# A change to a kernel

A Trainium2 kernel in raw Bass. Each change is traced through the code before it is run; then its result is given, and at the end why.

## The inputs

The reference program's inputs, by name, type and shape:

~~~text
x: float32 [16, 256, 512]
ctx_1024: float32 [16, 256, 512]
L0_attn_norm_w: float32 [512]
L0_attn_Wq: float32 [512, 512]
L0_attn_Wk: float32 [512, 512]
L0_attn_Wv: float32 [512, 512]
L0_attn_Wbeta: float32 [8, 512]
L0_attn_bbeta: float32 [8]
L0_attn_Wig: float32 [8, 512]
L0_attn_big: float32 [8]
L0_attn_Wog: float32 [8, 512]
L0_attn_bog: float32 [8]
L0_attn_Wout: float32 [512, 512]
L0_attn_bout: float32 [512]
L0_ffn_gamma: float32 [512]
L0_ffn_beta: float32 [512]
L0_ffn_gate_w: float32 [8, 512]
L0_ffn_w1: float32 [8, 512, 2048]
L0_ffn_b1: float32 [8, 2048]
L0_ffn_w2: float32 [8, 2048, 512]
L0_ffn_b2: float32 [8, 512]
~~~

## The kernel

This version passes the check below. Parts that the changes do not touch are left out, as marked.

~~~python
import math
from contextlib import ExitStack
import numpy as np
import concourse.bass as bass
from concourse import mybir
F32 = mybir.dt.float32
F32R = mybir.dt.float32r
ALU = mybir.AluOpType
ACT = mybir.ActivationFunctionType
P = 128
B, L, D = 16, 256, 512
NH, DH = 8, 64
HALF = DH // 2
NT = L // P
KC = D // P
WARM_UP = 13
E, F = 8, 2048
NM = 4
# ... lines 19 to 21 left out
SLAB = F // SC
# ... lines 23 to 25 left out
DW = P + L
RMS_EPS, LN_EPS = 1e-6, 1e-5
DECAY, THETA = 0.9, 10000.0
SBUF_FROM = 16512
class Step:
    def __init__(self, n, i=None, stride=1):
        self.n, self.i, self.stride = n, i, stride
    def __add__(self, k):
        return Step(self.n + k, self.i, self.stride)
    def __sub__(self, k):
        return self + (-k)
    def within(self, count):
        return 0 <= self.n < count
    def after(self, per, done=0):
        at = self.n * per + done
        return at if self.i is None else self.i * (self.stride * per) + at
    def pair(self, per, done=0):
        at = self.n // 2 * per + done
        return at if self.i is None else self.i * per + at
    @property
    def index(self):
        return self.after(1)
    @property
    def odd(self):
        return self.n % 2
# ... lines 51 to 59 left out
def layer_program(nc, scope, x, xT, ctx_in, norm_w, wT, wgT, bg, woutT, bout, gamma, beta, w1, b1, w2, b2,
# ... lines 61 to 66 left out
    T = NM * P
    home, top = {}, [SBUF_FROM]
    def sb(name, shape, dt=F32):
        home[name] = top[0]
        top[0] += -(-math.prod(shape[1:]) * 4 // 32) * 32
        return over(name, shape, dt, home[name])
    def over(name, shape, dt, at):
        return nc.alloc_sbuf_tensor_at(name, shape, dt, offset=at)
    def bank(name, cols=512):
# ... lines 76 to 84 left out
    bout_all = sb("bout_all", [P, 1, D])
# ... lines 86 to 95 left out
    xb = [xb_both[:, p * NT:(p + 1) * NT, :] for p in range(2)]
# ... lines 97 to 103 left out
    f_all = sb("f_all", [P, NH, DW])
    decays = sb("decays", [P, NH, DW])
    rot = sb("rot", [P, 2 * NT, 2 * D])
    rot_a, rot_b = [rot[:, j, :] for j in range(NT)], [rot[:, NT + j, :] for j in range(NT)]
    v_sb = [sb(f"v{p}", [P, NT, D]) for p in range(2)]
    qkT = sb("qkT", [P, 2, KC, L])
    qT, kT = qkT[:, 0], qkT[:, 1]
    probs = sb("probs", [P, 4, DW])
    yT_hi = sb("yT_hi", [P, KC, L], F32R)
    yT_lo = sb("yT_lo", [P, KC, L], F32R)
    ctx_parts = sb("ctx_parts", [P, 2 * NT, D], F32R)
    ctx_hi, ctx_lo = ctx_parts[:, 0:NT, :], ctx_parts[:, NT:2 * NT, :]
    res = sb("res", [P, NT, D])
# ... lines 117 to 139 left out
    turn = [bank(f"turn{n}") for n in range(2)]
    qk_ps = bank("qk_ps", 1024)
    v_ps = bank("v_ps")
    s_ps = bank("s_ps")
    y_ps = bank("y_ps")
    gate_ps = bank("gate_ps")
# ... lines 146 to 150 left out
    sumsq_done, rms_pre, rms_done = sem("sumsq_done"), sem("rms_pre"), sem("rms_done")
    rms_stored, rms_in, rope_scaled = sem("rms_stored"), sem("rms_in"), sem("rope_scaled")
    xb_done, xT_in = sem("xb_done"), sem("xT_in")
# ... lines 154 to 156 left out
    gates_turned, gates_tok = sem("gates_turned"), sem("gates_tok")
    f_stored, f_in, f_cleared, decay_done = sem("f_stored"), sem("f_in"), sem("f_cleared"), sem("decay_done")
    v_mm, qk_mm, v_done, rope_done = sem("v_mm"), sem("qk_mm"), sem("v_done"), sem("rope_done")
    rot_done, qo_done = sem("rot_done"), sem("qo_done")
    qk_turned, qkT_done = sem("qk_turned"), sem("qkT_done")
    s_mm, probs_done = sem("s_mm"), sem("probs_done")
    y_mm, y_hi_done, y_lo_done = sem("y_mm"), sem("y_hi_done"), sem("y_lo_done")
    out_mm, res_done, stats_done = sem("out_mm"), sem("res_done"), sem("stats_done")
# ... lines 165 to 168 left out
    ctx_hi_done, ctx_lo_done, mem_grown = sem("ctx_hi_done"), sem("ctx_lo_done"), sem("mem_grown")
    u_done, stats2_done, x2_done, x2_stored = sem("u_done"), sem("stats2_done"), sem("x2_done"), sem("x2_stored")
    CONSTS = 7
    W_GATES = KC
# ... lines 173 to 185 stand in the diff
        with eng.Fori(0, (B - 4) // 2) as i:
            for n in (2, 3):
                body(Step(n, i, 2))
        for n in range(B - 2, B + 2):
            body(Step(n))
# ... lines 191 to 198 left out
    e_minus_half = sb("minus_half_b", [P, NM])
    e_ln_eps = sb("ln_eps_b", [P, NM])
    gamma_sb = sb("gamma_sb", [P, KC])
    beta_sb = sb("beta_sb", [P, KC])
    b1_cols = sb("b1_cols", [P, E * FC])
    def later(name, at, cols=SLAB, k=KC, dt=F32R):
# ... lines 205 to 219 stand in the diff
    w2_hi = [later("w2_hi0", home["wqkv_hi"] + 2 * half), later("w2_hi1", home["wout_hi"])]
    w2_lo = [later("w2_lo0", home["wqkv_lo"] + 2 * half), later("w2_lo1", home["wout_lo"])]
    e_stats = [sb(f"stats_b{n}", [P, NM, 6]) for n in range(2)]
    e_mean_var = [sb(f"mean_var_b{n}", [P, NM, 2]) for n in range(2)]
# ... lines 224 to 230 stand in the diff
    w2_in = [sem(f"w2_in{s}") for s in range(2)]
    w1_hi_done, w1_lo_done = sem("w1_hi_done"), sem("w1_lo_done")
# ... lines 233 to 241 left out
    xnT_hi_done, xnT_lo_done = sem("xnT_hi_done"), sem("xnT_lo_done")
# ... lines 243 to 246 left out
    def late(e, c):
        return e.i is None and e.n == E - 1 and c >= FC - CS
# ... lines 249 to 254 left out
    with nc.Block() as block:
        @block.sync
        def _(sp):
            def load_x(b):
                if b.n >= 2:
                    sp.wait_ge(xb_done, (b - 2).after(1, 1))
                sp.dma_start(x_sb[b.odd][:], x[b.index].rearrange("(j p) d -> p j d", p=P)).then_inc(x_in[b.odd], 16)
# ... lines 262 to 268 left out
            for g in range(3):
                sp.dma_start(wg_raw[:, :, g * NH:(g + 1) * NH], wgT[g].rearrange("(k p) n -> p k n", p=P)).then_inc(const_in, 16)
                sp.dma_start(gate_bias[g * NH:(g + 1) * NH, :], bg[g].rearrange("(n a) -> n a", a=1)).then_inc(const_in, 16)
# ... lines 272 to 298 left out
            def body(b):
                if (b + 1).within(B):
                    spread_rms(b + 1)
                if (b + 2).within(B):
                    load_x(b + 2)
                    load_xT(b + 2)
                if b.within(B):
                    if b.n >= 2:
                        sp.wait_ge(u_done, (b - 2).after(NT, NT))
                    sp.dma_start(c_sb[b.odd][:], ctx_in[b.index].rearrange("(j p) d -> p j d", p=P)).then_inc(ctx_loaded[b.odd], 16)
                if (b - 2).within(B):
                    sp.wait_ge(x2_done, (b - 2).after(NT, NT))
                    two = (b - 2).index * NT
                    sp.dma_start(x2_dram[bass.ds(two, NT)].rearrange("j p d -> p j d"), res[:]).then_inc(x2_stored, 16)
                if (b + 1).within(B):
                    spread_f(b + 1)
# ... lines 315 to 322 left out
            def load_w1(e, s):
                sp.dma_start(w1_raw[s % 2][:], w1[e.index].rearrange("(k p) f -> p k f", p=P)[:, :, s * SLAB:(s + 1) * SLAB])\
                    .then_inc(w1_in[s % 2], 16)
            def load_w2(e, s):
                sp.dma_start(w2_raw[s % 2][:], w2[e.index].rearrange("(s c p) d -> s p c d", p=P, c=CS)[s])\
                    .then_inc(w2_in[s % 2], 16)
            def load_tokens(e):
                sp.dma_start(x2[:], x2_view[e.index]).then_inc(x2_in, 16)
            def load_b2(e):
                sp.dma_start(b2_all[:, 0, :], b2[e.index].partition_broadcast(P)).then_inc(b2_in, 16)
            def store(e):
                sp.wait_ge(out_done, e.after(NM, NM))
# ... lines 335 to 346 left out
            for n in range(0, 2):
                body(Step(n))
            with sp.Fori(0, (B - 4) // 2) as i:
# ... lines 350 to 373 stand in the diff
                expert(Step(0, i), True)
            expert(Step(E - 1), False)
            last = Step(E - 1)
            for m in range(NM):
                sp.wait_ge(out_done, last.after(NM, m + 1))
                sp.dma_start(out_view[last.index, :, m, :], e_res[:, m, :]).then_inc(out_stored, 16)
            sp.wait_ge(out_stored, 16 * (E - 1 + NM))
        @block.scalar
        def _(act):
            def square_x(b):
                act.wait_ge(x_in[b.odd], b.pair(16, 16))
                if b.n >= 1:
                    act.wait_ge(rms_pre, (b - 1).after(1, 1))
                    act.wait_ge(sumsq_done, (b - 1).after(NT, NT))
                for j in range(NT):
                    if j >= 1:
                        act.wait_ge(sumsq_done, b.after(NT, j))
                    act.activation(squares[:], x_sb[b.odd][:, j, :], ACT.Square, scale=float(D) ** -0.5,
                                   accum_out=sumsq[:, j:j + 1]).then_inc(sumsq_done, 1)
            def x_high(b):
                act.wait_ge(xT_in, b.after(16, 16))
                if b.n >= 2:
                    act.wait_ge(qk_mm, (b - 2).after(NT, NT))
                act.activation(xT_hi[b.odd], xT_raw[:], ACT.Copy).then_inc(xT_hi_done, 1)
            def scale_rope(b):
# ... lines 399 to 403 left out
                for j in range(NT):
                    act.activation(rope_x[:, j, :], rope_sb[:, j, :], ACT.Copy,
                                   scale=rms[:, b.odd, j:j + 1]).then_inc(rope_scaled, 1)
# ... lines 407 to 431 left out
            def gate(b):
                act.wait_ge(gates_summed, b.after(1, 1))
                if b.n >= 1:
                    act.wait_ge(f_stored, (b - 1).after(16, 16))
                    act.wait_ge(decay_done, (b - 1).after(NH, NH))
                    act.wait_ge(gates_turned, (b - 1).after(1, 1))
                act.activation(gates[:], gates_sum[:], ACT.Sigmoid, bias=gate_bias[:]).then_inc(gates_done, 1)
            def keep_qkT(b, j):
                if b.n == 0 and j == 0:
                    act.wait_ge(w_lo, W_OUT)
                if b.n >= 1 and j == 0:
                    act.wait_ge(s_mm, (b - 1).after(NH, NH))
                for n, dst in enumerate((qT, kT)):
                    act.wait_ge(qk_turned, b.after(2 * NT, 2 * j + n + 1))
                    act.activation(dst[:, :, j * P:(j + 1) * P], turn[n][:].rearrange("p (k t) -> p k t", k=KC),
                                   ACT.Copy).then_inc(qkT_done, 1)
            def square_ctx(b):
                act.wait_ge(ctx_loaded[b.odd], b.pair(16, 16))
# ... lines 450 to 455 left out
                act.activation(ctx_hi, c_sb[b.odd][:], ACT.Copy).then_inc(ctx_hi_done, 1)
            def grow_memory(b):
                for j in range(NT):
# ... lines 459 to 461 left out
                    act.activation(c_sb[b.odd][:, j, :], memory(b)[j], ACT.Identity, bias=one[:],
                                   scale=grow[:, j:j + 1]).then_inc(mem_grown, 1)
            def scale_x2(b):
                act.wait_ge(shift_done, b.after(1, 1))
                for j in range(NT):
                    act.activation(res[:, j, :], res[:, j, :], ACT.Identity, bias=shift[:, j:j + 1],
                                   scale=rstd[:, j:j + 1]).then_inc(x2_done, 1)
            def body(b):
                if (b - 1).within(B) and b.n <= B - 1:
                    keep_qkT(b - 1, 1)
                if (b + 1).within(B) and b.n >= 0:
                    x_high(b + 1)
# ... lines 474 to 494 stand in the diff
                    keep_qkT(b, 0)
                if (b + 1).within(B):
                    gate_low(b + 1)
                    gate(b + 1)
                if b.n == -1:
                    scale_rope(b + 1)
                    for n in (0, 1):
# ... lines 502 to 511 stand in the diff
                    scale_rope(b + 1)
            def split_w1(e, s):
                e, s = slab(e, s)
                act.wait_ge(w1_in[s % 2], e.after(16 * SC // 2, 16 * (s // 2 + 1)))
                if e.i is None and e.n == 0 and s < 2:
                    act.wait_ge(qk_mm, NT * B)
                else:
                    act.wait_ge(up_mm, e.after(FC, CS * (s - 1)))
                act.activation(w1_hi[s % 2][:], w1_raw[s % 2][:], ACT.Copy).then_inc(w1_hi_done, 1)
            def split_w2(e, s):
                e, s = slab(e, s)
                act.wait_ge(w2_in[s % 2], e.after(16 * SC // 2, 16 * (s // 2 + 1)))
                if e.i is None and e.n == 0 and s < 2:
                    if s == 1:
                        act.wait_ge(out_mm, NT * B)
                else:
                    act.wait_ge(down_mm, e.after(FC, CS * (s - 1)))
                act.activation(w2_hi[s % 2][:], w2_raw[s % 2][:], ACT.Copy).then_inc(w2_hi_done, 1)
            def token_high(e, k):
                act.wait_ge(xn_turned, e.after(KC, k + 1))
                act.activation(turn[k % 2][:], turn[k % 2][:], ACT.Identity, bias=beta_sb[:, k:k + 1],
                               scale=gamma_sb[:, k:k + 1]).then_inc(xnT_done, 1)
                act.wait_ge(xnT_done, e.after(KC, k + 1))
                act.activation(xnT_hi[e.odd][:, k, :], turn[k % 2][:], ACT.Copy).then_inc(xnT_hi_done, 1)
            def expert_normalize(e, n):
                src, dst = ((x2, xn), (e_res, e_res))[n]
                act.wait_ge(e_shift_done[n], e.after(1, 1))
# ... lines 539 to 545 stand in the diff
            def gelu(e, c):
                act.wait_ge(up_mm, e.after(FC, c + 1))
                act.activation(up_ps[c % 2][:], up_ps[c % 2][:], ACT.Gelu,
# ... lines 549 to 556 stand in the diff
                    if c % CS == 1 and (more or c // CS + 1 < SC):
                        split_w2(e, c // CS + 1)
                    if c == 3 and e.n >= 1:
                        expert_normalize(e - 1, 1)
                    if c == 9 and more:
                        expert_normalize(e + 1, 0)
# ... lines 563 to 567 left out
        def _(pool):
# ... lines 569 to 586 left out
            def rms_scale(b):
                pool.wait_ge(sumsq_done, b.after(NT, NT))
                if b.n >= 2:
                    pool.wait_ge(rope_scaled, (b - 2).after(NT, NT))
                    pool.wait_ge(gates_tok, (b - 2).after(NT + 1, NT + 1))
                    pool.wait_ge(rms_stored, (b - 2).after(32, 32))
                scale = rms[:, b.odd, :]
                pool.tensor_tensor(scale, sumsq[:], rms_eps[:], ALU.add).then_inc(rms_pre, 1)
# ... lines 595 to 599 left out
            def norm_scale(b):
# ... lines 601 to 607 left out
                pool.tensor_tensor(rstd[:], mean_var[1][:, :, 1], shift[:], ALU.add).then_inc(var_eps, 1)
# ... lines 609 to 614 left out
            def context_low(b):
# ... lines 616 to 618 left out
                pool.tensor_tensor(ctx_lo, c_sb[b.odd][:], ctx_hi.bitcast(F32), ALU.subtract).then_inc(ctx_lo_done, 1)
            def rotate(b, j):
                pool.wait_ge(rope_done, b.after(NT, j + 1))
                a = rot_a[j]
                pool.tensor_tensor(a, a, rot_b[j], ALU.add).then_inc(rot_done, 1)
# ... lines 624 to 627 left out
            def residual(b):
                pool.wait_ge(x_in[b.odd], b.pair(16, 16))
                if b.n == 0:
                    pool.wait_ge(tables_in, 16 * 3)
                if b.n >= 2:
                    pool.wait_ge(res_done, (b - 2).after(NT, NT))
                pool.tensor_tensor(xb[b.odd][:], x_sb[b.odd][:], bout_all[:].broadcast_to([P, NT, D]), ALU.add).then_inc(xb_done, 1)
            def body(b):
                if (b + 1).within(B):
                    if b.n == -1:
                        x_low(b + 1)
                    rms_scale(b + 1)
                    if b.n >= 0:
                        x_low(b + 1)
                if (b - 2).within(B):
                    norm_scale(b - 2)
                if (b - 1).within(B):
                    context_low(b - 1)
                if b.n == B:
# ... lines 647 to 658 stand in the diff
                pool.tensor_tensor(e_rstd[n][:], e_mean_var[n][:, :, 1], e_ln_eps[:], ALU.add).then_inc(e_var_eps[n], 1)
                pool.tensor_tensor(e_shift[n][:], e_mean_var[n][:, :, 0], minus_one[:], ALU.mult).then_inc(e_minus_mean[n], 1)
                pool.wait_ge(e_var_eps[n], e.after(1, 1))
                pool.tensor_tensor(e_rstd[n][:], e_rstd[n][:], e_minus_half[:], ALU.pow).then_inc(e_rstd_done[n], 1)
                pool.wait_ge(e_minus_mean[n], e.after(1, 1))
                pool.wait_ge(e_rstd_done[n], e.after(1, 1))
                pool.tensor_tensor(e_shift[n][:], e_shift[n][:], e_rstd[n][:], ALU.mult).then_inc(e_shift_done[n], 1)
            def add_b2(e):
                pool.wait_ge(x2_in, e.after(16, 16))
                pool.wait_ge(b2_in, e.after(16, 16))
                pool.wait_ge(xn_done, e.after(NM, NM))
                if e.n >= 1:
                    pool.wait_ge(e_res_done, e.after(NM, 0))
                else:
                    pool.wait_ge(u_done, NT * B)
                pool.tensor_tensor(x2b[:], x2[:], b2_all[:].broadcast_to([P, NM, D]), ALU.add).then_inc(x2b_half, 1)
                pool.wait_ge(x2b_half, e.after(1, 1))
                pool.tensor_tensor(x2b[:], x2b[:], x2[:], ALU.add).then_inc(x2b_done, 1)
            def first_w1_low():
                pool.wait_ge(w1_hi_done, 1)
                pool.tensor_tensor(w1_lo[0], w1_raw[0], w1_hi[0].bitcast(F32), ALU.subtract).then_inc(w1_lo_done, 1)
            def split_w2(e, s):
                e, s = slab(e, s)
                pool.wait_ge(w2_hi_done, e.after(SC, s + 1))
                pool.tensor_tensor(w2_lo[s % 2][:], w2_raw[s % 2][:], w2_hi[s % 2][:].bitcast(F32), ALU.subtract)\
                    .then_inc(w2_lo_done, 1)
# ... lines 685 to 704 left out
            last = Step(E - 1)
# ... lines 706 to 712 left out
        def _(dve):
# ... lines 714 to 735 left out
            def token_gates(b):
# ... lines 737 to 742 left out
                for j in range(NT):
                    dve.tensor_scalar(g_tok[:, j, :], tok[:, j, NH:2 * NH], rms[:, b.odd, j:j + 1], float(DH) ** -0.5,
                                      ALU.mult, ALU.mult).then_inc(gates_tok, 1)
                dve.tensor_copy(o_tok[:, b.odd], tok[:, :, 2 * NH:NG]).then_inc(gates_tok, 1)
            def clear_f(b):
# ... lines 748 to 750 left out
                dve.memset(f_all[:, :, P:P + 1], 0.0).then_inc(f_cleared, 1)
            def scan(b, n):
                dve.wait_ge(f_cleared, b.after(1, 1))
                if b.n >= 1:
                    dve.wait_ge(probs_done, (b - 1).after(NH, n + 1))
                dve.tensor_tensor_scan(decays[:, n, :], f_all[:, n, :], diag[:], 0.0, ALU.mult, ALU.add).then_inc(decay_done, 1)
            def gate_v(b, j):
                dve.wait_ge(v_mm, b.after(NT, j + 1))
                dve.wait_ge(gates_tok, b.after(NT + 1, NT + 1))
                if b.n >= 2 and j == 0:
                    dve.wait_ge(y_mm, (b - 2).after(KC, KC))
                dve.tensor_tensor(v_sb[b.odd][:, j, :].rearrange("p (h d) -> p h d", h=NH),
                                  v_ps[:].rearrange("p (h d) -> p h d", h=NH),
                                  g_tok[:, j, :].unsqueeze(2).broadcast_to([P, NH, DH]), ALU.mult).then_inc(v_done, 1)
            def rope_parts(b, j):
                dve.wait_ge(qk_mm, b.after(NT, j + 1))
                dve.wait_ge(rope_scaled, b.after(NT, j + 1))
                if b.n >= 1:
                    dve.wait_ge(qk_turned, (b - 1).after(2 * NT, 2 * NT))
# ... lines 770 to 777 left out
            def weigh(b, n):
                dve.wait_ge(s_mm, b.after(NH, n + 1))
                dve.wait_ge(decay_done, b.after(NH, n + 1))
                if n >= 4:
                    dve.wait_ge(y_mm, b.after(KC, (n - 4) // 2 + 1))
                elif b.n >= 1:
                    dve.wait_ge(y_mm, (b - 1).after(KC, (n + 4) // 2 + 1))
                dve.tensor_tensor(probs[:, n % 4, :], score_banks(b)[n % 2][:, 0:DW], decays[:, n, :], ALU.mult).then_inc(probs_done, 1)
            def y_low(b, c):
# ... lines 787 to 799 stand in the diff
                    dve.wait_ge(eps_scaled, (b - 1).after(2, 1))
                elif n == 1 and b.n >= 1:
                    dve.wait_ge(minus_mean, (b - 1).after(1, 1))
                    dve.wait_ge(var_eps, (b - 1).after(1, 1))
                for j in range(NT):
                    dve.wait_ge(made, b.after(NT, j + 1))
                    dve.bn_stats(stats[:, j, :], res[:, j, :]).then_inc(seen, 1)
                dve.wait_ge(seen, b.after(NT, NT))
                dve.memset(moment[:], 0.0)
                for j in range(NT):
                    dve.bn_aggr(mean_var[n][:, j, :], stats[:, j, :]).then_inc(mean_done[n], 1)
            def add_memory(b):
                dve.wait_ge(mean_done[0], b.after(NT, NT))
                for j in range(NT):
                    dve.wait_ge(mem_grown, b.after(NT, j + 1))
                    dve.scalar_tensor_tensor(out=res[:, j, :], in0=res[:, j, :], scalar=mean_var[0][:, j, 0:1],
                                             in1=c_sb[b.odd][:, j, :], op0=ALU.subtract, op1=ALU.mult).then_inc(u_done, 1)
            def body(b):
                if b.n == B + 1:
# ... lines 819 to 826 stand in the diff
                    if (b - 1).within(B) and n % 2 == 0:
                        weigh(b - 1, n)
                        weigh(b - 1, n + 1)
                    if b.within(B) and n == 2:
                        token_gates(b)
# ... lines 832 to 839 stand in the diff
                    if b.within(B) and n == 3:
                        rope_parts(b, 0)
# ... lines 842 to 847 left out
                    if b.n == 0 and n >= NH - KC:
                        weights_low(3, [n - (NH - KC)])
                if (b - 1).within(B):
                    y_low(b - 1, KC - 1)
                if b.within(B):
# ... lines 853 to 869 stand in the diff
                    dve.tensor_copy(sums[:].rearrange("p a t -> p (a t)"), memory_raw[:, 0:2 * P]).then_inc(sums_made, 1)
            def expert_stats(e, n):
                src = (x2, e_res)[n]
                if n == 0:
                    dve.wait_ge(x2_in, e.after(16, 16))
                for m in range(NM):
                    if n == 1:
                        dve.wait_ge(e_res_done, e.after(NM, m + 1))
                    dve.bn_stats(e_stats[n][:, m, :], src[:, m, :]).then_inc(e_stats_done[n], 1)
                dve.wait_ge(e_stats_done[n], e.after(NM, NM))
                dve.memset(moment[:], 0.0)
                for m in range(NM):
                    dve.bn_aggr(e_mean_var[n][:, m, :], e_stats[n][:, m, :]).then_inc(e_mean_done[n], 1)
            def token_low(e, k):
                dve.wait_ge(xnT_hi_done, e.after(KC, k + 1))
                dve.tensor_tensor(xnT_lo[e.odd][:, k, :], turn[k % 2][:], xnT_hi[e.odd][:, k, :].bitcast(F32), ALU.subtract)\
                    .then_inc(xnT_lo_done, 1)
            def split_hidden(e, c):
# ... lines 888 to 893 stand in the diff
                dve.tensor_tensor(low, up_ps[c % 2][:], high.bitcast(F32), ALU.subtract).then_inc(hid_lo_done, 1)
            def finish(e):
                dve.wait_ge(out_stored, e.after(16, 0))
                for m in range(NM):
                    dve.wait_ge(tile_mm, m + 1)
                    dve.tensor_tensor(e_res[:, m, :], acc[m][:], x2b[:, m, :], ALU.add).then_inc(e_res_done, 1)
                    dve.wait_ge(e_res_done, e.after(NM, m + 1))
                    dve.bn_stats(e_stats[1][:, m, :], e_res[:, m, :]).then_inc(e_stats_done[1], 1)
                    dve.wait_ge(e_stats_done[1], e.after(NM, m + 1))
# ... lines 903 to 910 left out
            def expert_residual(e):
                dve.wait_ge(down_mm, e.after(FC, FC))
                dve.wait_ge(x2b_done, e.after(1, 1))
                if e.n >= 1:
# ... lines 915 to 924 stand in the diff
                        split_hidden(e, c)
                    if e.n >= 1:
                        if c == 0:
                            expert_residual(e - 1)
                        if c == 1:
                            expert_stats(e - 1, 1)
# ... lines 931 to 939 left out
        def _(pe):
# ... lines 941 to 943 left out
            def gate_products(b):
# ... lines 945 to 947 left out
                else:
                    pe.wait_ge(gates_tok, (b - 1).after(NT + 1, NT + 1))
# ... lines 950 to 963 left out
            def project_share(b, g):
# ... lines 965 to 971 left out
                elif k == 0 and n == 0 and j == 0 and b.n >= 2:
                    pe.wait_ge(mem_grown, (b - 2).after(NT, NT))
# ... lines 974 to 978 left out
                mm = exact_product(pe, dst, xT_hi[b.odd][:, k, tok], xT_lo[b.odd][:, k, tok],
                                   wqkv_hi[:, k, n * D:(n + 1) * D], wqkv_lo[:, k, n * D:(n + 1) * D],
                                   k == 0, k == KC - 1)
                if k == KC - 1 and n == 2:
                    mm.then_inc(v_mm, 1)
                if k == KC - 1 and n == 1:
                    mm.then_inc(qk_mm, 1)
# ... lines 986 to 992 stand in the diff
                        else:
                            pe.wait_ge(ident_made, 3)
                        for k in range(KC):
                            mm = pe.transpose(turn[n][:, k * P:(k + 1) * P],
                                              rot_a[j][:, n * D + k * P:n * D + (k + 1) * P], ident[:])
                        mm.then_inc(qk_turned, 1)
            def scores(b, c):
                if c == 0:
# ... lines 1001 to 1019 stand in the diff
                y = value_bank(b, c)
                v = v_sb[b.odd]
                pe.wait_ge(probs_done, b.after(NH, 2 * c + 2))
                for n in (2 * c, 2 * c + 1):
                    rows = slice(n % 2 * DH, (n % 2 + 1) * DH)
                    pe.matmul(y[rows, 0:L], v[:, 0, n * DH:(n + 1) * DH], probs[:, n % 4, P:DW],
                              start=True, stop=False)
                for n in (2 * c, 2 * c + 1):
                    rows = slice(n % 2 * DH, (n % 2 + 1) * DH)
                    mm = pe.matmul(y[rows, P:L], v[:, 1, n * DH:(n + 1) * DH], probs[:, n % 4, 0:P],
                                   start=False, stop=True)
                mm.then_inc(y_mm, 1)
            def slot(b, n):
                if b.within(B):
                    project_share(b, 3 * n)
                    project_share(b, 3 * n + 1)
# ... lines 1036 to 1046 stand in the diff
                    if n == 2:
# ... lines 1048 to 1062 stand in the diff
                            pe.wait_ge(y_lo_done, b.after(KC, k + 1))
                        tok = slice(j * P, (j + 1) * P)
                        mm = exact_product(pe, out_banks(b)[j][:], yT_hi[:, k, tok], yT_lo[:, k, tok],
                                           wout_hi[:, k, :], wout_lo[:, k, :], k == 0, k == KC - 1)
                    mm.then_inc(out_mm, 1)
            def cross_memory(b):
                if b.n == 0:
                    pe.wait_ge(sums_made, 1)
                pe.wait_ge(ctx_lo_done, b.after(1, 1))
                if (b + 1).within(B):
                    pe.wait_ge(rope_done, (b + 1).after(NT, NT))
                now, later = memory(b)
                pe.matmul(now, sums[:, 0, :], ctx_hi[:, 0, :], start=True, stop=False)
                pe.matmul(now, sums[:, 0, :], ctx_lo[:, 0, :], start=False, stop=True).then_inc(mem_mm, 1)
                pe.matmul(later, sums[:, 0, :], ctx_hi[:, 1, :], start=True, stop=False)
                pe.matmul(later, sums[:, 0, :], ctx_lo[:, 1, :], start=False, stop=False)
                pe.matmul(later, sums[:, 1, :], ctx_hi[:, 0, :], start=False, stop=False)
                pe.matmul(later, sums[:, 1, :], ctx_lo[:, 0, :], start=False, stop=True).then_inc(mem_mm, 1)
            def body(b):
                for n in range(NH):
                    slot(b, n)
                if b.n == B:
                    cross_memory(b - 1)
                if b.within(B):
                    turn_qk(b, 0)
                if (b + 1).within(B):
# ... lines 1089 to 1094 stand in the diff
                    turn_qk(b, 1)
            def turn_tokens(e, k):
                if k == 0:
# ... lines 1098 to 1103 stand in the diff
            def up(e, c, k):
                s = c // CS
                if k == 0:
                    if c % CS == 0:
                        pe.wait_ge(w1_lo_done, e.after(SC, s + 1))
                    if c >= 2 or e.n >= 1:
                        pe.wait_ge(hid_lo_done, e.after(FC, c - 1))
# ... lines 1111 to 1117 stand in the diff
                mm = exact_product(pe, up_ps[c % 2][:], w1_hi[s % 2][:, k, cols], w1_lo[s % 2][:, k, cols],
                                   xnT_hi[e.odd][:, k, :], xnT_lo[e.odd][:, k, :], k == 0, k == KC - 1)
                if k == KC - 1:
                    mm.then_inc(up_mm, 1)
# ... lines 1122 to 1126 left out
            def down(e, c):
# ... lines 1128 to 1130 left out
                for m in range(NM):
                    if c == 0 and e.n >= 1:
                        pe.wait_ge(e_res_done, e.after(NM, m + 1 - NM))
                    elif c == 0 and m < NT:
                        pe.wait_ge(res_done, NT * (B - 1) + m + 1)
                    elif c == 0:
                        pe.wait_ge(mem_grown, NT * (B - 1))
                    mm = down_share(e, c, m)
                mm.then_inc(down_mm, 1)
            def down_tiles(e):
                pe.wait_ge(w2_lo_done, e.after(SC, SC))
                for m in range(NM):
# ... lines 1143 to 1145 left out
                        mm = down_share(e, c, m)
                    mm.then_inc(tile_mm, 1)
# ... lines 1148 to 1154 stand in the diff
                        turn_tokens(e + 1, c - 11)
                if more:
                    for k in range(KC):
                        up(e + 1, 0, k)
# ... lines 1159 to 1201 left out
~~~

## The check

Each version is built for the chip and then run in the instruction-level simulator with its race detector on. The run must end, and the outputs must be finite and agree with the reference within bounds. A version can fail by a data race, a semaphore race, a deadlock, NaN or inf, wrong values, a read of memory that it has not written, or a refusal by the build. The simulator fills memory that was never written with NaN and refuses most reads of bytes that still belong to an earlier tile.

## Change 1, to the kernel above

~~~diff
--- before.py
+++ after.py
@@ -173,13 +173,13 @@
     W_OF = {2: W_GATES + KC, 0: W_GATES + 2 * KC, 1: W_GATES + 3 * KC}
     W_OUT = W_GATES + 4 * KC
     def score_banks(b):
-        return (s_ps, gate_ps) if b.n == B - 1 and b.i is None else turn
+        return turn
     def value_bank(b, c):
-        return y_ps if c % 2 == 0 or b.n == B - 1 and b.i is None else s_ps
+        return (y_ps, s_ps)[c % 2]
     def out_banks(b):
-        return (s_ps, y_ps) if b.n == B - 1 and b.i is None else (y_ps, s_ps)
+        return y_ps, s_ps
     def memory(b):
-        return (turn[0][:], turn[1][:]) if b.n == B - 1 and b.i is None else (qk_ps[:, 0:D], qk_ps[:, D:2 * D])
+        return qk_ps[:, 0:D], qk_ps[:, D:2 * D]
     def steps(eng, body):
         for n in range(-1, 2):
             body(Step(n))
@@ -205,15 +205,15 @@
         return over(name, [P, k, cols], dt, at)[:]
     half = KC * T * 4
     x2 = x_both[:]
-    xn = later("xn", home["rot"], D, NM, F32)
+    xn = later("xn", home["xT_parts0"], D, NM, F32)
     xnT_hi = [later("xnT_hi0", home["wqkv_hi"]), later("xnT_hi1", home["decays"])]
     xnT_lo = [later("xnT_lo0", home["wqkv_lo"]), later("xnT_lo1", home["qkT"])]
     x2b = c_both[:]
     e_res = xb_both[:]
-    b2_all = v_sb[0][:, 0:1, :]
-    hid_hi, hid_lo = [[on_y.rearrange("p k t -> p (k t)")[:, n * T:(n + 1) * T] for n in range(2)]
-                      for on_y in (yT_hi[:], yT_lo[:])]
-    w1_raw = [later("w1_raw0", home["xT_parts0"], dt=F32), later("w1_raw1", home["f_all"], dt=F32)]
+    b2_all = probs[:, 0:2, :].rearrange("p n c -> p (n c)")[:, 0:D].unsqueeze(1)
+    hid_hi, hid_lo = [[over(f"hid_{part}{n}", [P, T], F32R, home[at] + n * T * 4)[:] for n in range(2)]
+                      for part, at in (("hi", "bout_all"), ("lo", "v0"))]
+    w1_raw = [later("w1_raw0", home["f_all"], dt=F32), later("w1_raw1", home["rot"], dt=F32)]
     w2_raw = [later("w2_raw0", home["xT_raw"], dt=F32), later("w2_raw1", home["rot"] + half, dt=F32)]
     w1_hi = [later("w1_hi0", home["wqkv_hi"] + half), later("w1_hi1", home["xT_parts1"])]
     w1_lo = [later("w1_lo0", home["wqkv_lo"] + half), later("w1_lo1", home["ctx_parts"])]
@@ -224,7 +224,7 @@
     e_rstd = [sb(f"rstd_b{n}", [P, NM]) for n in range(2)]
     e_shift = [sb(f"shift_b{n}", [P, NM]) for n in range(2)]
     minus_one = sb("minus_one", [P, NM])
-    acc = [s_ps, y_ps, qk_ps[:, 0:D], qk_ps[:, D:2 * D]]
+    acc = [y_ps, s_ps, qk_ps[:, 0:D], qk_ps[:, D:2 * D]]
     up_ps = [v_ps, gate_ps]
     e_const_in = sem("const_in_b")
     w1_in = [sem(f"w1_in{s}") for s in range(2)]
@@ -350,24 +350,22 @@
                 for n in (2, 3):
                     body(Step(n, i, 2))
             body(Step(B - 2))
+            sp.wait_ge(xb_done, B)
+            sp.wait_ge(x2_stored, 16 * (B - 3))
+            load_tokens(Step(0))
             body(Step(B - 1))
             ahead, last = Step(0), Step(B - 1)
-            sp.wait_ge(sumsq_done, last.after(NT, NT))
-            sp.wait_ge(xb_done, last.after(1, 1))
-            sp.wait_ge(x2_stored, 16 * (B - 3))
-            load_tokens(ahead)
-            sp.wait_ge(qk_mm, (last - 1).after(NT, NT))
-            load_w1(ahead, 0)
             sp.wait_ge(gates_turned, last.after(1, 1))
             sp.wait_ge(f_stored, last.after(16, 16))
             load_w2(ahead, 0)
-            sp.wait_ge(y_mm, (last - 1).after(KC, KC))
+            sp.wait_ge(decay_done, last.after(NH, NH))
+            load_w1(ahead, 0)
+            sp.wait_ge(qk_turned, last.after(2 * NT, 2 * NT))
+            load_w1(ahead, 1)
+            load_w2(ahead, 1)
+            body(Step(B))
+            sp.wait_ge(y_mm, last.after(KC, KC))
             load_b2(ahead)
-            body(Step(B))
-            sp.wait_ge(decay_done, last.after(NH, NH))
-            load_w1(ahead, 1)
-            sp.wait_ge(qk_turned, last.after(2 * NT, 2 * NT))
-            load_w2(ahead, 1)
             body(Step(B + 1))
             sp.wait_ge(x2_stored, 16 * B)
             with sp.Fori(0, E - 1) as i:
@@ -474,21 +472,17 @@
                     square_x(b + 1)
                 if b.n == 0:
                     weights_high(3)
-                if b.n == B:
-                    expert_normalize(Step(0), 0)
-                    act.wait_ge(e_const_in, 16 * 3)
-                    token_high(Step(0), 0)
-                    token_high(Step(0), 1)
                 for c in range(KC):
                     if (b - 1).within(B):
                         y_high(b - 1, c)
-                    if b.n == B and c == 0:
-                        token_high(Step(0), 2)
-                        token_high(Step(0), 3)
-                    if b.n == B and c == 2:
-                        split_w2(Step(0), 0)
                     if (b - 2).within(B) and b.n <= B and c == 0:
                         scale_x2(b - 2)
+                    if b.n == B - 1 and c == 2:
+                        expert_normalize(Step(0), 0)
+                    if b.n == B and c in (1, 3):
+                        gelu(Step(0), c // 2)
+                    if b.n == B and c == 0:
+                        split_w2(Step(0), 0)
                 if b.n == -1:
                     weights_high(2)
                 if b.within(B):
@@ -502,10 +496,12 @@
                         weights_high(n)
                 if b.n == B - 1:
                     split_w1(Step(0), 0)
+                    act.wait_ge(e_const_in, 16 * 3)
+                    for k in range(KC):
+                        token_high(Step(0), k)
+                    keep_qkT(b, 1)
                 if (b - 1).within(B):
                     grow_memory(b - 1)
-                if b.n == B - 1:
-                    keep_qkT(b, 1)
                 if b.within(B):
                     square_ctx(b)
                 if b.n >= 0 and (b + 1).within(B):
@@ -539,7 +535,7 @@
                 if n == 0 and e.n >= 1:
                     act.wait_ge(xn_turned, e.after(KC, 0))
                 elif n == 0:
-                    act.wait_ge(qk_turned, 2 * NT * B)
+                    act.wait_ge(qk_mm, NT * (B - 1))
                 for m in range(NM):
                     act.activation(dst[:, m, :], src[:, m, :], ACT.Identity, bias=e_shift[n][:, m:m + 1],
                                    scale=e_rstd[n][:, m:m + 1]).then_inc((xn_done, out_done)[n], 1)
@@ -549,8 +545,9 @@
                                bias=b1_cols[:, bass.ds(e.after(FC, c), 1)]).then_inc(gelu_done, 1)
             def expert(e, more):
                 for c in range(FC):
-                    gelu(e, c)
-                    if e.i is None and e.n == 0 and c == 1:
+                    if c >= 2 or e.i is not None or e.n != 0:
+                        gelu(e, c)
+                    if e.i is None and e.n == 0 and c == 3:
                         scale_x2(Step(B - 1))
                     if c % CS == 0 and (more or c // CS + 1 < SC):
                         split_w1(e, c // CS + 1)
@@ -647,12 +644,13 @@
                     split_w2(Step(0), 0)
                 if b.within(B):
                     rotate(b, 0)
+                if b.n == B - 1:
+                    expert_scale(Step(0), 0)
                 if b.within(B):
                     rotate(b, 1)
                 if (b + 1).within(B):
                     residual(b + 1)
                 if b.n == B - 1:
-                    expert_scale(Step(0), 0)
                     first_w1_low()
             def expert_scale(e, n):
                 pool.wait_ge(e_mean_done[n], e.after(NM, NM))
@@ -787,13 +785,12 @@
                 dve.wait_ge(y_hi_done, b.after(KC, c + 1))
                 dve.tensor_tensor(yT_lo[:, c, :], value_bank(b, c)[:, 0:L], yT_hi[:, c, :].bitcast(F32),
                                   ALU.subtract).then_inc(y_lo_done, 1)
-            def add_residual(b):
-                if b.n >= 1:
+            def add_residual(b, j):
+                if b.n >= 1 and j == 0:
                     dve.wait_ge(x2_stored, (b - 1).after(16, 16))
                 dve.wait_ge(xb_done, b.after(1, 1))
-                for j in range(NT):
-                    dve.wait_ge(out_mm, b.after(NT, j + 1))
-                    dve.tensor_tensor(res[:, j, :], out_banks(b)[j][:], xb[b.odd][:, j, :], ALU.add).then_inc(res_done, 1)
+                dve.wait_ge(out_mm, b.after(NT, j + 1))
+                dve.tensor_tensor(res[:, j, :], out_banks(b)[j][:], xb[b.odd][:, j, :], ALU.add).then_inc(res_done, 1)
             def norm_stats(b, n):
                 made, seen = ((res_done, stats_done), (u_done, stats2_done))[n]
                 if n == 0 and b.n >= 1:
@@ -819,8 +816,6 @@
                     add_memory(b - 2)
                     norm_stats(b - 2, 1)
                 for n in range(NH):
-                    if b.n == B and n in (2, 4, 6):
-                        y_low(b - 1, n // 2 - 1)
                     if (b - 2).within(B) and b.n <= B and n == 0:
                         add_memory(b - 2)
                         norm_stats(b - 2, 1)
@@ -832,8 +827,12 @@
                         gate_v(b, 0)
                     if (b - 1).within(B) and b.n != B and n in (3, 5, 7):
                         y_low(b - 1, (n - 3) // 2)
-                    if b.n == B:
-                        first_tokens(n)
+                    if b.n == B and n in (3, 5, 7):
+                        y_low(b - 1, (n - 3) // 2)
+                    if b.n == B and n == 4:
+                        split_hidden(Step(0), 0)
+                    if b.n == B - 1 and n == 4:
+                        expert_stats(Step(0), 0)
                     if b.n == 0 and n == 0:
                         weights_low(1)
                         dve.wait_ge(w_lo, W_OF[1])
@@ -853,17 +852,17 @@
                     rope_parts(b, 1)
                 if b.n == -1:
                     weights_low(2)
-                if b.n == B - 1:
-                    expert_stats(Step(0), 0)
                 if (b + 1).within(B):
                     sum_gates(b + 1)
-                if (b - 1).within(B):
-                    add_residual(b - 1)
-                    if b.n == B:
-                        split_hidden(Step(0), 0)
-                    norm_stats(b - 1, 0)
                 if b.n == B:
                     split_hidden(Step(0), 1)
+                if (b - 1).within(B):
+                    for j in range(NT):
+                        add_residual(b - 1, j)
+                        if b.n == B - 1:
+                            token_low(Step(0), 2 * j)
+                            token_low(Step(0), 2 * j + 1)
+                    norm_stats(b - 1, 0)
                 if b.n == -1:
                     weights_low(0)
                     dve.wait_ge(tables_in, 16 * 3)
@@ -888,6 +887,9 @@
                 dve.wait_ge(gelu_done, e.after(FC, c + 1))
                 if (c >= 2 or e.n >= 1) and not late(e, c):
                     dve.wait_ge(down_mm, e.after(FC, c - 1))
+                elif not late(e, c):
+                    dve.wait_ge(xb_done, B)
+                    dve.wait_ge(y_mm, KC * (B - 1))
                 high, low = hidden_parts(e, c)
                 dve.tensor_copy(high, up_ps[c % 2][:]).then_inc(hid_hi_done, 1)
                 dve.wait_ge(hid_hi_done, e.after(FC, c + 1))
@@ -915,10 +917,6 @@
                     dve.wait_ge(out_stored, e.after(16, 0))
                 for m in range(NM):
                     dve.tensor_tensor(e_res[:, m, :], acc[m][:], x2b[:, m, :], ALU.add).then_inc(e_res_done, 1)
-            def first_tokens(n):
-                if n in (1, 3):
-                    token_low(Step(0), n - 1)
-                    token_low(Step(0), n)
             def expert(e, more):
                 for c in range(FC):
                     if c >= 2 or e.n >= 1:
@@ -986,7 +984,9 @@
             def turn_qk(b, j):
                     pe.wait_ge(qo_done, b.after(NT, j + 1))
                     for n in range(2):
-                        if j == 1:
+                        if j == 1 and b.n == B - 1 and b.i is None:
+                            pe.wait_ge(xnT_lo_done, KC - 1 + n)
+                        elif j == 1:
                             pe.wait_ge(qkT_done, b.after(2 * NT, n + 1))
                         elif b.n >= 1:
                             pe.wait_ge(probs_done, (b - 1).after(NH, NH))
@@ -1001,19 +1001,13 @@
                     pe.wait_ge(qkT_done, b.after(2 * NT, 2 * NT))
                 if c >= 1:
                     pe.wait_ge(probs_done, b.after(NH, 2 * c))
-                elif b.n == B - 1 and b.i is None:
-                    pe.wait_ge(res_done, (b - 1).after(NT, NT))
-                    pe.wait_ge(gates_tok, b.after(NT + 1, NT + 1))
                 halves = (slice(0, DH), slice(DH, 2 * DH))
                 for rows, bank in zip(halves, score_banks(b)):
                     pe.matmul(bank[:, 0:P], kT[rows, c, P:L], qT[rows, c, P:L], start=True, stop=True)
                 for rows, bank in zip(halves, score_banks(b)):
                     pe.matmul(bank[:, P:DW], kT[rows, c, 0:P], qT[rows, c, 0:L], start=True, stop=True).then_inc(s_mm, 1)
             def weighted_values(b, c):
-                single = b.n == B - 1 and b.i is None
-                if c >= 1 and single:
-                    pe.wait_ge(y_lo_done, b.after(KC, c))
-                elif c >= 2:
+                if c >= 2:
                     pe.wait_ge(y_lo_done, b.after(KC, c - 1))
                 elif c == 0 and b.n >= 1:
                     pe.wait_ge(res_done, (b - 1).after(NT, NT))
@@ -1036,11 +1030,10 @@
                 late_turn = b.n <= B - 1
                 if (b - 1).within(B) and (n % 2 == 0 and not (late_turn and n == 0) or late_turn and n == 1):
                     scores(b - 1, n // 2)
-                if b.n == B and n < KC:
-                    turn_tokens(Step(0), n)
-                elif b.n == B:
-                    up(Step(0), 0, n - KC)
-                if (b - 1).within(B) and b.n != B and n in (2, 4, 6):
+                if b.n == B and n % 2 == 1:
+                    for k in (n // 2 * 2, n // 2 * 2 + 1):
+                        up(Step(0), k // KC, k % KC)
+                if (b - 1).within(B) and n in (2, 4, 6):
                     weighted_values(b - 1, n // 2 - 1)
                 if b.within(B):
                     project_share(b, 3 * n + 2)
@@ -1048,15 +1041,16 @@
                         turn_gates(b)
                 if (b - 1).within(B) and late_turn and n == 0:
                     turn_qk(b - 1, 1)
-                if (b - 1).within(B) and (n == NH - 1 or b.n == B and n % 2 == 1):
+                if (b - 1).within(B) and n == NH - 1:
                     weighted_values(b - 1, n // 2)
             def project_out(b):
                 if b.n == 0:
                     pe.wait_ge(w_lo, W_OUT)
                 for j in range(NT):
-                    if j == 0 and b.n == B - 1 and b.i is None:
-                        pe.wait_ge(probs_done, b.after(NH, NH))
-                    elif j == 0:
+                    if b.n == B - 2 and b.i is None and j == 1:
+                        turn_tokens(Step(0), 0)
+                        turn_tokens(Step(0), 1)
+                    if j == 0:
                         pe.wait_ge(y_lo_done, b.after(KC, KC - 1))
                     for k in range(KC):
                         if j == 0:
@@ -1089,6 +1083,9 @@
                     gate_products(b + 1)
                 if (b - 1).within(B):
                     project_out(b - 1)
+                if b.n == B - 1:
+                    turn_tokens(Step(0), 2)
+                    turn_tokens(Step(0), 3)
                 if (b - 1).within(B) and b.n != B:
                     cross_memory(b - 1)
                 if b.n == B - 1:
@@ -1098,6 +1095,8 @@
                     pe.wait_ge(xn_done, e.after(NM, NM))
                 if k >= 2 or e.n >= 1:
                     pe.wait_ge(xnT_lo_done, e.after(KC, k - 1))
+                else:
+                    pe.wait_ge(qkT_done, 2 * NT * (B - 1) + k + 1)
                 for m in range(NM):
                     mm = pe.transpose(turn[k % 2][:, m * P:(m + 1) * P], xn[:, m, k * P:(k + 1) * P], ident[:])
                 mm.then_inc(xn_turned, 1)
@@ -1111,7 +1110,7 @@
                     elif c == 0:
                         pe.wait_ge(v_done, NT * B)
                     else:
-                        pe.wait_ge(probs_done, NH * B)
+                        pe.wait_ge(gates_tok, (NT + 1) * B)
                 if c == 0:
                     pe.wait_ge(xnT_lo_done, e.after(KC, k + 1))
                 cols = slice(c % CS * P, (c % CS + 1) * P)
@@ -1148,7 +1147,8 @@
             def expert(e, more):
                 for c in range(1, FC):
                     for k in range(KC):
-                        up(e, c, k)
+                        if c >= 2 or e.i is not None or e.n != 0:
+                            up(e, c, k)
                     if not late(e, c - 1):
                         down(e, c - 1)
                     if more and 11 <= c < 11 + KC:
~~~

### Trace

1. Hunks in order.
- Bank helpers: the last batch (15) loses its special banks. Scores use `turn`, values alternate y_ps/s_ps, outputs use y_ps/s_ps, and memory uses both halves of `qk_ps`.
- Homes: xn moves to xT_parts0, b2_all into probs, hid_hi to bout_all, hid_lo to v0, w1_raw to f_all and rot.
- `acc`: the first two banks swap. acc[2] and acc[3] stay the halves of `qk_ps`.
- SP: load_tokens moves before body(15), the weight loads are reordered, and load_b2 follows y_mm of batch 15.
- ACT: expert_normalize(0,0) and the token_high calls move into body(15). gelu(0,0) and gelu(0,1) move into body(16), and scale_x2(15) moves to c==3.
- Pool: expert_scale goes between the two rotates.
- DVE: add_residual is split by j, with token_low between. expert_stats moves to n==4, and split_hidden changes position and gains waits.
- PE: turn_tokens moves into body(15), and up for c=0,1 into the slots of body(16). Waits of scores, weighted_values and project_out change.

2. Early token load. `sp.wait_ge(xb_done, B)` replaces a list that also named sumsq_done. Does square_x(15) still precede the overwrite of x_both? Pool runs rms_scale(15), which waits on sumsq_done for both tiles, before residual(15), which raises xb_done to 16. The order therefore follows through Pool. x2_stored 16*13 is waited for when exactly 13 stores (0..12) have been issued.

3. xn in xT_parts0. The writer is ACT after `act.wait_ge(qk_mm, NT * (B - 1))`, which is 30: the projections of batch 14, the last user of the even copy. xn_done reaches 4 before turn_tokens reads it.

4. Could body(15) deadlock?
- DVE n==3 does rope_parts(15,0), and n==4 does expert_stats after x2_in. Pool runs rotate(15,0), then expert_scale. ACT normalizes after y_high(14,2).
- PE runs turn_qk(15,0), and ACT raises qkT_done to 61 and 62. PE finishes project_out j=0, then turn_tokens 0 and 1, whose waits are 61 and 62.
- ACT runs split_w1, whose load needs decay_done 128 and whose own wait is qk_mm 32. It then runs token_high 0 and 1.
- DVE runs add_residual(14,0), then token_low 0 and 1. PE's tokens 2 and 3 wait for xnT_lo_done 1 and 2. turn_qk(15,1) waits for 3 and 4, which token_low 2 and 3 give after out_mm 30.
Every wait has its producer earlier in this chain, so no cycle appears in the printed lines.

5. Body(16), slots.
- PE's odd slots finish up c=0 at n=3 and c=1 at n=7. up c=1 in gate_ps waits for gates_tok 48, the same count the removed score code used to guard that bank.
- ACT's gelu(0,0) follows y_high(15,1), whose y_mm comes from slot 4. DVE's split_hidden(0,0) at n==4 follows weigh(15,4) and (15,5), so it does not hold slot 4. gelu(0,1) needs up_mm 2 from slot 7, and y_high(15,3) needs y_mm 64 from the same slot.
This part also drains.

6. New homes.
- w1_raw0 in f_all (12288 bytes) takes 8192 after decay_done 128.
- w1_raw1 and w2_raw1 are the two 8192-byte halves of rot (16384), loaded after qk_turned 64.
- b2_all takes 512 of the 768 columns of two probs rows, after y_mm 64.
- hid_lo fills v0 exactly (4096 bytes), after y_mm 60.
- hid_hi needs 4096 bytes from bout_all, which has only 2048. The tensor behind it lies in left-out lines, so nothing is concluded from it.

7. Value and output banks of batch 15. project_out j=0 writes y_ps after y_lo_done count 3 (c=2 was the last user). j=1 writes s_ps after the k=3 wait for count 4. weighted_values c=2 and 3 wait for y_lo_done 1 and 2. Each reuse has a matching count.

8. Memory banks of batch 15, first direction: can cross_memory(15) overwrite `qk_ps` while ACT still reads batch 14's result? DVE's add_memory(14) waits for mem_grown 30 before weigh(15,0), whose probs_done PE awaits in weighted_values(15,0). PE is thus ordered after that read.

9. Second direction: after cross_memory(15), who may overwrite `qk_ps`? grow_memory(15) reads `memory(b)[j]`, now `qk_ps`, on ACT and raises mem_grown to 31 and 32. The next PE writer of `qk_ps` is down(0,0). It writes acc[0..3]. For m=2 and 3 the printed guard is `pe.wait_ge(mem_grown, NT * (B - 1))`, which is 30. That covers batch 14 only. It sufficed while batch 15's memory lay in turn[0] and turn[1], but the diff moved that memory and left this line alone.

10. Does another wait order it? On ACT, grow_memory(15) comes after gelu(0,1), so only an ACT increment issued after it would help.
- PE's res_done 31 and 32 come from add_residual(15,0/1). Those wait on out_mm, xb_done, x2_stored of batch 14 and, by DVE order, split_hidden(0,1) with gelu_done 2. All precede the growth on ACT.
- add_memory(15), which does wait on mem_grown 32, runs in DVE's body(17), after res_done.
- w2_lo_done 1 follows split_w2(0,0), at c==0 of ACT's body(16), also earlier.
- hid_lo_done 1 follows gelu(0,0).
Lines 1128-1130 are left out; every first-hidden or first-w2 count they could plausibly use also precedes the growth. No path from mem_grown 32 to PE appears.

11. Consequence. TensorE may write acc[2] and acc[3] while ScalarE reads the same banks and quadrants. The Trainium skill's PSUM page says that hardware does not arbitrate such a pair: it is a bank collision, and the accesses must be guarded by semaphore per bank. The result could also be wrong memory values, but the unordered pair exists on every schedule, and the detector looks for that.

12. Weighing. The token pipeline, the weight loads and the score banks close. The `qk_ps` reuse does not: batch 15's growth reads it while the guard counts only to 30. No cycle is met earlier. The forecast is a data race on `qk_ps` between grow_memory(15) and the first down product of expert 0, with the unseen neighbour of bout_all a lesser doubt.

Verdict before the run: it fails with a data race (chance of passing: 10 in 100).

### Result

The version failed with a data race.

~~~text
PsumBankConflict: PSUM bank conflict (core 0): PE WRITE(qk_ps) and the earlier Activation READ(qk_ps) both use PSUM bank 2, partitions 0-31, and nothing orders them: the earlier instruction is Activation instruction #386 and engine PE is only synchronized with Activation instructions through #385.
Prior Instruction I-884 : ACT Activation wait:S[ctx_lo_done]>=16 out=[dt.float32@c_both_61_set+1024:[[2048, 128], [1, 512]]] in=[dt.float32@qk_ps_set:[[1024, 128], [1, 512]], dt.float32@one_88_set:[[1, 128], [1, 1]], dt.float32@memory_raw_84_set+258:[[260, 128], [1, 1]], 0] func=ActivationFunctionType.Identity  update:S[mem_grown]++1
Current Instruction I-5221 :  PE Matmult wait:S[mem_grown]>=30 out=[dt.float32@qk_ps_set:[[1024, 128], [1, 512]]] in=[dt.float32r@w2_hi0_122_set:[[2048, 128], [1, 512]], dt.float32r@hid_hi0_110_set+256:[[512, 128], [1, 128]]] start_tensor_calc=True stop_tensor_calc=False tile_size=(128, 128) tile_position=(0, 0) 
~~~

## Trying a fix

Step 9 of the trace found it. PE's down product I-5221 overwrites qk_ps with mem_grown>=30, while Activation #386 (I-884), still reading bank 2, is the growth that raises it to 31. Both new memory halves need covering, so down must wait for NT * B, 32.

~~~diff
--- before.py
+++ after.py
@@ -1134,5 +1134,5 @@
                         pe.wait_ge(res_done, NT * (B - 1) + m + 1)
                     elif c == 0:
-                        pe.wait_ge(mem_grown, NT * (B - 1))
+                        pe.wait_ge(mem_grown, NT * B)
                     mm = down_share(e, c, m)
                 mm.then_inc(down_mm, 1)
~~~

Count 32 follows both growth reads of batch 15, so acc[2] and acc[3] are free when PE writes them. No cycle appears: cross_memory(15) precedes down(0, 0) on PE, and growth follows gelu(0, 1), whose up products are already issued. The growth's other waits are left out. The larger risk is a hidden second fault, chiefly hid_hi reaching past bout_all or an unseen weight-reload guard. The known race should be gone, and a pass is likelier than not. Chance of passing: 83 in 100.

The patched version passed the check.

The pass confirms that `NT * B` orders the named pair and that nothing hidden behind it fails; the patched version was not run on a chip. It cures the fault with slightly more order than needed. `memory(b)[0]` is read by the growth that raises 31, so the product of m=2 needs only 31; the product of m=3 needs 32.

## Why change 1 failed

The rule is that accesses of two engines to one PSUM bank and quadrant must be ordered, by a wait on the pair or through other waits; the message and the Trainium skill's PSUM page give it. Here the guard on `mem_grown` had to give that order, since no other wait did. Before the change, batch 15's memory lay in `turn`, so batch 14's growth was the last to read `qk_ps` and 30 was enough. On a chip the run could end with a collision error or with wrong data whenever the two overlap; not run.

The trace in hindsight. The forecast was right. Steps 9 and 10 decided it, and both hold.

Step 10 rested partly on the left-out start of `down`; the message confirms that nothing there ordered the pair. Step 6 left the neighbour of `bout_all` open, and its 8192 bytes for a slab rest on the unprinted SC. The patched version keeps the `hid_hi` placement and passed, so the check found no fault in it. The same run ended, so the order of work in steps 4 and 5 did not deadlock.

To carry over. When a change moves the last batch's data into a PSUM bank that a later phase reuses, check that the later phase's first write is ordered after the last batch's accesses to that bank. Where no other wait gives that order, recount the reuse guard's semaphore value so that it does.
